# Linear-attention block with residual, then a normalised sigmoid recurrence over the sequence

A Trainium2 kernel in raw Bass, and a series of changes to it. Each change is traced through the code, then its result is given.

The kernel walks each image in chunks of 512 tokens. A first pass transposes a chunk, normalises it, forms queries and keys, and accumulates the running softmax sums `Z` and `G`; `mixer` turns these into one matrix `MT` per image, and a second pass applies it, normalises, adds the residual and stores the result to `x1_scratch`. A scan then runs a sigmoid recurrence over 16 blocks of 64 steps on segments of 1024 tokens, with one sweep when a bound on `V` holds and `J` sweeps otherwise. TensorE fills PSUM banks, ScalarE, VectorE and Pool compute on rings of two or four slots, and SP issues most of the DMAs. In the two passes each compute engine's program is a software pipeline whose steps reach back by a lag, and explicit semaphores, most of them counted per chunk through `S.upto(lag)`, order the engines.

## The inputs

The reference program's inputs, by name, type and shape:

~~~text
x: float32 [16, 128, 128, 128]
L0_conv_w_qkv: float32 [384, 128]
L0_conv_w_out: float32 [128, 128]
L0_conv_b_out: float32 [128]
L0_conv_g: float32 [128]
L0_ffn_W: float32 [128, 128]
L0_ffn_V: float32 [128, 128]
L0_ffn_gamma: float32 [128]
L0_ffn_beta: float32 [128]
~~~

## The kernel

This version passes the check below. Parts that the changes do not touch are left out, as marked.

~~~python
import numpy as np
import concourse.bass as bass
from concourse import mybir
from contextlib import ExitStack
F32 = mybir.dt.float32
BF16 = mybir.dt.bfloat16
I32 = mybir.dt.int32
ALU = mybir.AluOpType
ACT = mybir.ActivationFunctionType
AX = mybir.AxisListType.X
C = 128
HEADS = 4
DH = C // HEADS
CH = 512
TL = CH // 128
SEG = 1024
SG = 4
ST = CH // SG
T = 64
GS = 4
NG = T // GS
RING = 2
CONTRACT = 1.01
HEAD = 8
def build(nc, x, w_qkv, w_out, b_out, g, W, V, gamma, beta, out):
    B, _, N = x.shape
    NC = N // CH
    J = N // SEG
    NB = SEG // T
    COLS = B * J
    CC = COLS // 2
    XP = 1
    IPM = SEG // ST
    TOK = B * N
    assert J % SG == 0 and IPM % 4 == 0 and ST % T == 0 and SG % XP == 0 and NB % 2 == 0 and CC * GS <= 512
    assert NC > HEAD and NC % 8 == 0 and B % 2 == 0
    x1_s = nc.dram_tensor("x1_scratch", (NB, C, COLS, T), F32).ap()
    r_s = nc.dram_tensor("r_scratch", (3, NB, XP, T, COLS // XP), BF16).ap()
    x_v = x.rearrange("b c (m s n) -> b c m s n", s=SG, n=SEG)
    with ExitStack() as ctx:
        def sem(name):
            return ctx.enter_context(nc.semaphore(name))
        def sb(name, shape, dt=F32, stack=ctx):
            return stack.enter_context(nc.sbuf_tensor(name, shape, dt))
        bank = [ctx.enter_context(nc.psum_tensor(f"bank{i}", [C, 512], F32)) for i in range(8)]
        ident = sb("ident", [C, C])
        VT = sb("VT", [C, C])
        WzT = sb("WzT", [C, C])
        zbias = sb("zbias", [C, 1])
        r_all = sb("r_all", [C, TOK // C])
        ones = sb("ones", [64, C], BF16)
        y = [sb(f"y{c}", [C, RING, GS, CC]) for c in range(2)]
        y_start = [sb(f"y_start{c}", [C, CC]) for c in range(2)]
        n_sweeps = sb("n_sweeps", [1, 1], I32)
        w_in, ident_ok = sem("w_in"), sem("ident_ok")
        wT_ps, cert = sem("wT_ps"), sem("cert")
        wT_sb, setup, setup_pool, dve_chain = (sem(s) for s in ("wT_sb", "setup", "setup_pool", "dve_chain"))
        x_in = [sem(f"x_in{i}") for i in range(4)]
        xT_ps, x_bn, x_mv, x_var, x_rstd, x_mr, stat, ln = (
            sem(s) for s in ("xT_ps", "x_bn", "x_mv", "x_var", "x_rstd", "x_mr", "stat", "ln"))
        xh_ps, xh_sb, k_ps, kc_max, k_max, ek_sb, ekT_ps, ekT_sb, g_ps, z_upd, g_upd = (
            sem(s) for s in ("xh_ps", "xh_sb", "k_ps", "kc_max", "k_max", "ek_sb", "ekT_ps", "ekT_sb", "g_ps", "z_upd", "g_upd"))
        q_ps, q_max, q_sub, q_exp, q_tot, q_rec, q_nrm, qh_ps, qh_sb = (
            sem(s) for s in ("q_ps", "q_max", "q_sub", "q_exp", "q_tot", "q_rec", "q_nrm", "qh_ps", "qh_sb"))
        img_init, img_rz, gs_sb, gT_ps, gT_sb, ctx_ps, ctx_sb, m_ps, m_sb = (
            sem(s) for s in ("img_init", "img_rz", "gs_sb", "gT_ps", "gT_sb", "ctx_ps", "ctx_sb", "m_ps", "m_sb"))
        x2_in = [sem(f"x2_in{i}") for i in range(4)]
        q_in = [sem(f"q_in{i}") for i in range(4)]
        o_ps, o_sq, o_sum, o_var, o_rstd, o_nrm, on_ps, x1_sb, x1T_ps, s_bn, s_mv, s_var, s_rstd, gram_ps, s_kept, thT_sb = (
            sem(s) for s in ("o_ps", "o_sq", "o_sum", "o_var", "o_rstd", "o_nrm", "on_ps", "x1_sb", "x1T_ps", "s_bn", "s_mv", "s_var",
                             "s_rstd", "gram_ps", "s_kept", "thT_sb"))
        W_mid = sem("W_mid")
        x1_st = [sem(f"x1_st{i}") for i in range(4)]
        r_perm, r_split, r_st = (sem(s) for s in ("r_perm", "r_split", "r_st"))
        bn_c, bn_ps, bn_var, bn_veps, bn_rstd, bn_w, bn_wps, bn_done = (
            sem(s) for s in ("bn_c", "bn_ps", "bn_var", "bn_veps", "bn_rstd", "bn_w", "bn_wps", "bn_done"))
        settled = {e.engine: sem(f"settled_{n}") for n, e in (("sp", nc.sync), ("pool", nc.gpsimd), ("dve", nc.vector))}
        r_in = [sem(f"r_in{p}") for p in range(2)]
        x1_in = [sem(f"x1_in{p}") for p in range(2)]
        out_st = [sem(f"out_st{p}") for p in range(2)]
        start_ok = [sem(f"start_ok{c}") for c in range(2)]
        r_ps = [sem(f"r_ps{c}") for c in range(2)]
        th_ok = [sem(f"th_ok{c}") for c in range(2)]
        z_done = [sem(f"z_done{c}") for c in range(2)]
        pre_ps = [sem(f"pre_ps{c}") for c in range(2)]
        y_sb = [sem(f"y_sb{c}") for c in range(2)]
        slot_free = [sem(f"slot_free{c}") for c in range(2)]
        a = ExitStack()
        def sa(name, shape, dt=F32):
            return sb(name, shape, dt, a)
# ... lines 91 to 99 left out
        WT = sa("WT", [C, C])
# ... lines 101 to 103 left out
        cert_row = sa("cert_row", [1, 4])
        minus_half = sa("minus_half", [C, TL])
        veps = sa("veps", [C, 3, TL])
        zeros = sa("zeros", [C, C + 1])
        rP = sa("rP", [C, IPM, COLS])
        rS = sa("rS", [C, 3, IPM, COLS], BF16)
        cov = sa("cov", [C, C + 1])
        Wz = sa("Wz", [C, C])
        xin = sa("xin", [C, 4, CH])
        bn6 = sa("bn6", [C, TL, 6])
        mv = sa("mv", [C, 2, TL, 2])
        rstd = sa("rstd", [C, 2, TL])
        nmr = sa("nmr", [C, 2, TL])
        mr = sa("mr", [C, TL])
        xhT = sa("xhT", [C, 4, TL, C])
        xh = sa("xh", [C, 2, CH])
        nmax = sa("nmax", [C, 2])
        ncmax = sa("ncmax", [C, 1])
        alpha = sa("alpha", [C, 4])
        zc = sa("zc", [C, 4])
        Z = sa("Z", [C, 1])
        G = sa("G", [C, C])
        Gs = sa("Gs", [C, C])
        GT = sa("GT", [C, C])
        ctxT = sa("ctxT", [C, C])
        MT = sa("MT", [C, C])
        ek = sa("ek", [C, 2, CH])
        ekT = sa("ekT", [C, 2, CH])
        q_mx = sa("q_mx", [C, TL * HEADS])
# ... lines 133 to 152 left out
        x1T_b = [bank[4], bank[7]]
        def settle(eng):
            eng.sem_inc(settled[eng.engine], 1)
        class Step:
            def __init__(self, b, s, k=None):
                self.b, self.s, self.k = b, s, k
            def has(self, lag):
                if self.k is None:
                    return 0 <= self.s - lag < NC
                assert self.s >= lag
                return True
            def local(self, lag):
                return self.s - lag if self.k is None else self.k * 4 + (self.s - lag)
            def later_image(self):
                return not (isinstance(self.b, int) and self.b == 0)
            def upto(self, lag):
                return self.b * NC + self.local(lag) + 1
            def slot(self, lag, ring):
                return (self.s - lag) % ring
            def in_slot(self, lag, ring):
                c = (self.s - lag) // ring + 1
                return self.b * (NC // ring) + (c if self.k is None else c + self.k * (4 // ring))
        A1_DEPTH, A2_DEPTH = 4, 5
        EARLY = A2_DEPTH - 1
        def images(eng, a1, mixer, a2):
            def loop(b, step):
                with eng.Fori(0, (NC - HEAD) // 4) as k:
                    for s in range(HEAD, HEAD + 4):
                        step(Step(b, s, k))
# ... lines 182 to 200 left out
        def store_r(eng, half):
            dst = r_s.rearrange("e (i k) x t q -> e k t i (x q)", k=ST // T)
            for e in range(3):
                eng.wait_ge(r_split, e + 1)
                for k in range(half, ST // T, 2):
                    eng.dma_start(dst[e, k], rS[k * T:(k + 1) * T, e]).then_inc(r_st, 16)
        a.close()
        x1_t = [sb("x1_t0", [C, COLS, T])]
# ... lines 209 to 217 left out
        SWEEP = NB * NG
        y0 = [yb[:].rearrange("p (x b j) -> p x b j", x=XP, j=J // XP) for yb in y_start]
        def load_x1(sp, blk, p):
            sp.dma_start(x1_t[p][:], x1_s[bass.ds(blk, 1)].rearrange("o c s t -> (o c) s t")).then_inc(x1_in[p], 16)
        def scan_dma(sp):
            def load_r(blk, p):
                sp.dma_start(r_t[r_rows[p]], r_s[:, bass.ds(blk, 1)].rearrange("e o x t q -> e (o x) t q")).then_inc(r_in[p], 16)
            sp.wait_ge(bn_done, 1)
            load_r(NB - 1, 1)
            sweeps = sp.value_load(n_sweeps[0:1, 0:1], min_val=1, max_val=J)
            with sp.Fori(0, sweeps) as w:
                def loads(blk, p, used, stored):
                    if used is not None:
                        for c in range(2):
                            sp.wait_ge(th_ok[c], used)
                            settle(sp)
                    load_r(blk, p)
                    if stored is not None:
                        sp.wait_ge(out_st[p], stored)
                        settle(sp)
                    load_x1(sp, blk, p)
                def store(blk, p):
                    for c in range(2):
                        sp.wait_ge(slot_free[c], w * SWEEP + blk * NG + NG + RING)
                        settle(sp)
                    src = x1_t[p][:].rearrange("c (b j) t -> c b j t", j=J)
                    for b in range(B):
                        sp.dma_start(out_v[bass.ds(blk, 1), :, b].rearrange("o c j t -> (o c) j t"), src[:, b]).then_inc(out_st[p], 16)
                stores = w * (NB // 2)
                loads(0, 0, None, None)
                loads(1, 1, w * SWEEP + NG, None)
                with sp.Fori(0, (NB - 2) // 2) as k:
                    for p in range(2):
                        store(2 * k + p, p)
                        loads(2 * k + 2 + p, p, w * SWEEP + (2 * k + p + 2) * NG, (stores + k + 1) * 16 * B)
                for p in range(2):
                    store(NB - 2 + p, p)
                for p in range(2):
                    sp.wait_ge(out_st[p], (stores + NB // 2) * 16 * B)
                    settle(sp)
        def scan_tensor(pe):
            def block_steps(group, p, loaded, start, ahead):
                def r_piece(g, c):
                    q, h = (p, g) if g < NG else (1 - p, g - NG)
                    if h == 0 and c == 0:
                        pe.wait_ge(r_in[q], 16 * (loaded if q == p else loaded + 1 - p))
                    if not isinstance(group, int) or group + g > 0:
                        pe.wait_ge(th_ok[c], group + g)
                    pe.matmul(r_b[c][:, 0:GS * CC], ones[r_rows[q]], r_t[r_rows[q], :, h * GS:(h + 1) * GS, c * (CC // XP):(c + 1) * (CC // XP)]
                              .rearrange("e x u q -> e u x q"), start=True, stop=True).then_inc(r_ps[c], 1)
                def z_piece(g, u, c):
                    if u == 0:
                        pe.wait_ge(th_ok[c], group + g + 1)
                    i = pe.matmul(z_b[c][g % 2][:, u * CC:(u + 1) * CC], WzT[:], th_t[c][:, g % 2, u, :],
                                  start=(u == 0), stop=False, skip_group_check=True)
                    if u == GS - 1:
                        i.then_inc(z_done[c], 1)
# ... lines 275 to 313 left out
        def scan_scalar(act):
            def block_steps(group, used):
                for g in range(NG):
                    for u in range(GS):
                        for c in range(2):
                            act.wait_ge(pre_ps[c], (group + g) * GS + u + 1)
                            if u == 0 and used is not None:
                                act.wait_ge(slot_free[c], used + g + 1)
                            act.activation(y[c][:, g % RING, u, :], z_b[c][g % 2][:, u * CC:(u + 1) * CC], ACT.Sigmoid,
                                           bias=zbias[:]).then_inc(y_sb[c], 1)
            act.wait_ge(bn_done, 1)
            block_steps(0, None)
# ... lines 326 to 329 left out
        def scan_vector(dve):
            def block_steps(group, p, loaded, first, ahead):
                def scale(g, c):
                    q, h = (p, g) if g < NG else (1 - p, g - NG)
                    if h == 0 and c == 0:
                        dve.wait_ge(x1_in[q], 16 * (loaded if q == p else loaded + 1 - p))
                    dve.wait_ge(r_ps[c], group + g + 1)
                    if not isinstance(group, int) or group + g > 1:
                        dve.wait_ge(z_done[c], group + g - 1)
                    dve.tensor_tensor(th_t[c][:, g % 2].rearrange("p u (x q) -> p u x q", x=XP),
                                      x1_t[q][:, c * CC:(c + 1) * CC, h * GS:(h + 1) * GS].rearrange("p (q x) u -> p u x q", x=XP),
                                      r_b[c][:, 0:GS * CC].rearrange("p (u x q) -> p u x q", u=GS, x=XP),
                                      ALU.mult).then_inc(th_ok[c], 1)
                if first:
                    for g in range(2):
# ... lines 345 to 372 left out
        def scan_pool(pool):
            def block_adds(group, p):
                for g in range(NG):
                    for c in range(2):
                        pool.wait_ge(y_sb[c], (group + g + 1) * GS)
                        dst = x1_t[p][:, c * CC:(c + 1) * CC, g * GS:(g + 1) * GS].rearrange("p (q x) u -> p q x u", x=XP)
                        pool.tensor_tensor(dst, dst, y[c][:, g % RING, :, :].rearrange("p u (x q) -> p q x u", x=XP),
                                           ALU.add).then_inc(slot_free[c], 1)
            sweeps = pool.value_load(n_sweeps[0:1, 0:1], min_val=1, max_val=J)
            with pool.Fori(0, sweeps) as w:
# ... lines 383 to 388 left out
        def _(sp):
            sp.dma_start(wqkv_in[:], w_qkv.rearrange("(a p) c -> p a c", p=C)).then_inc(w_in, 16)
            sp.dma_start(wout_in[:], w_out).then_inc(w_in, 16)
            sp.dma_start(W_in[:], W).then_inc(w_in, 16)
# ... lines 393 to 397 left out
            def chunk(b, m, i):
                n = i % IPM * ST
                return x_v[b, :, bass.ds(m + i // IPM, 1), :, n:n + ST].rearrange("c o s n -> c (o s) n")
            def load_a1(b, m, i):
                sp.dma_start(xin[:, i % 4, :].rearrange("c (s n) -> c s n", n=ST), chunk(b, m, i)).then_inc(x_in[i % 4], 16)
            def load_x2(b, m, i):
                sp.dma_start(x2in[:, i % 4, :].rearrange("c (s n) -> c s n", n=ST), chunk(b, m, i)).then_inc(x2_in[i % 4], 16)
            def load_q(m, i):
                sp.dma_start(qin[:, i % 4, :], q_image[:, bass.ds((IPM * m + i) * CH, CH)]).then_inc(q_in[i % 4], 16)
            def store_x1(b, m, i):
                nb = ST // T
                sp.wait_ge(x1_sb, b * NC + IPM * m + i + 1)
                src = x1o[:, i % 4, :].rearrange("c (s k t) -> c k s t", k=nb, t=T)
                for k in range(nb):
                    sp.dma_start(x1_s[i * nb + k, :, bass.ds(b * J + SG * m, SG), :], src[:, k]).then_inc(x1_st[i % 4], 16)
            def one_image(b, first, last):
                E = NC // IPM
                L = NC // 4
                def turn1(m, i):
                    sp.wait_ge(xT_ps, b * NC + IPM * m + i + 1)
                    load_a1(b, m, i + 4)
                with sp.Fori(0, E - 1) as m:
                    for i in range(IPM):
                        turn1(m, i)
                for i in range(IPM - 4):
                    turn1(E - 1, i)
                for i in range(4):
                    load_x2(b, 0, i)
                if not first:
                    for u in range(4):
                        sp.wait_ge(x1_st[u], b * L * 16 * (ST // T))
                        settle(sp)
                sp.wait_ge(qh_sb, (b + 1) * NC)
                settle(sp)
                for i in range(4):
                    load_q(0, i)
                if not last:
                    for i in range(4):
                        load_a1(b + 1, 0, i)
                def turn2(m, i, ahead=True):
                    if ahead:
                        sp.wait_ge(o_ps, b * NC + IPM * m + i + 1)
                        load_q(m, i + 4)
                    store_x1(b, m, i)
                    if ahead:
                        load_x2(b, m, i + 4)
                with sp.Fori(0, E - 1) as m:
                    for i in range(IPM):
                        turn2(m, i)
                for i in range(IPM):
                    turn2(E - 1, i, ahead=i < IPM - 4)
            for i in range(4):
                load_a1(0, 0, i)
            one_image(0, True, B == 1)
            if B > 2:
                with sp.Fori(1, B - 1) as b:
                    one_image(b, False, False)
            one_image(B - 1, False, True)
            for u in range(4):
                sp.wait_ge(x1_st[u], B * NC * 4 * (ST // T))
            sp.wait_ge(gram_ps, B * NC)
            load_x1(sp, NB - 1, 1)
            store_r(sp, 0)
            sp.wait_ge(r_st, 3 * (ST // T) * 16)
            scan_dma(sp)
        @block.tensor
        def _(pe):
            pe.wait_ge(w_in, 8 * 16)
            pe.wait_ge(ident_ok, 1)
            srcs = [wqkv_in[:, 0, :], wqkv_in[:, 1, :], wqkv_in[:, 2, :], wout_in[:]]
            for i, s in enumerate(srcs):
                pe.transpose(bank[1][:, i * C:(i + 1) * C], s, ident[:]).then_inc(wT_ps, 1)
            pe.wait_ge(W_mid, 1)
            for i, s in enumerate([W_in[:], V_in[:]]):
                pe.transpose(bank[2][:, i * C:(i + 1) * C], s, ident[:]).then_inc(wT_ps, 1)
            pe.wait_ge(wT_sb, 6)
            pe.matmul(bank[3][:, 0:C], VT[:], VT[:], start=True, stop=True).then_inc(wT_ps, 1)
            pe.wait_ge(cert, 1)
            pe.transpose(bank[3][0:1, C:2 * C], small[:, 0:1], ident[:]).then_inc(wT_ps, 1)
            pe.matmul(gram[:, 0:C + 1], zeros[:, 0:C], zeros[:], start=True, stop=False, skip_group_check=True)
            pe.wait_ge(setup, 1)
            def step(S):
                if S.has(0):
                    pe.wait_ge(x_in[S.slot(0, 4)], 16 * S.in_slot(0, 4))
                    if S.has(2):
                        pe.wait_ge(ln, S.upto(2))
                    elif S.later_image():
                        pe.wait_ge(o_nrm, S.b * NC)
                    for t in range(TL):
                        i = pe.transpose(xT_b[S.slot(0, 2)][:, t * C:(t + 1) * C], xin[:, S.slot(0, 4), t * C:(t + 1) * C], ident[:])
                    i.then_inc(xT_ps, 1)
                if S.has(2):
                    pe.wait_ge(xh_sb, S.upto(2))
                    if S.has(3):
                        pe.wait_ge(ek_sb, S.upto(3))
                    elif S.later_image():
                        pe.wait_ge(thT_sb, S.b * NC - 1)
                    pe.matmul(k_b[:], WkT[:], xh[:, S.slot(2, 2), :], start=True, stop=True).then_inc(k_ps, 1)
                if S.has(4):
                    pe.wait_ge(q_nrm, S.upto(4))
                    pe.wait_ge(g_upd, S.upto(4))
                    for t in range(TL):
                        i = pe.transpose(tr_b[:, t * C:(t + 1) * C], qhT[:, S.slot(4, 2), t * C:(t + 1) * C], ident[:])
                    i.then_inc(qh_ps, 1)
                if S.has(2):
                    if S.has(3):
                        pe.wait_ge(q_sub, S.upto(3))
                    for t in range(TL):
                        i = pe.matmul(q_b[:, t * C:(t + 1) * C], xh[:, S.slot(2, 2), t * C:(t + 1) * C], WqT[:], start=True, stop=True)
                    i.then_inc(q_ps, 1)
                if S.has(1):
                    pe.wait_ge(ln, S.upto(1))
                    if S.has(2):
                        pe.wait_ge(xh_sb, S.upto(2))
                    elif S.later_image():
                        pe.wait_ge(x1_sb, S.b * NC)
                    for t in range(TL):
                        i = pe.transpose(xh_b[:, t * C:(t + 1) * C], xhT[:, S.slot(1, 4), t, :], ident[:])
                    i.then_inc(xh_ps, 1)
                if S.has(3):
                    pe.wait_ge(ekT_sb, S.upto(3))
                    if S.has(4):
                        pe.wait_ge(qh_sb, S.upto(4))
                    for t in range(TL):
                        i = pe.matmul(tr_b[:, 0:C], ekT[:, S.slot(3, 2), t * C:(t + 1) * C], xhT[:, S.slot(3, 4), t, :],
                                      start=(t == 0), stop=(t == TL - 1))
                    i.then_inc(g_ps, 1)
                if S.has(2):
                    pe.wait_ge(ek_sb, S.upto(2))
                    if S.has(3):
                        pe.wait_ge(ekT_sb, S.upto(3))
                    elif S.later_image():
                        pe.wait_ge(thT_sb, S.b * NC)
                    for t in range(TL):
                        i = pe.transpose(ekT_b[:, t * C:(t + 1) * C], ek[:, S.slot(2, 2), t * C:(t + 1) * C], ident[:])
                    i.then_inc(ekT_ps, 1)
            def mixer(b):
                pe.wait_ge(qh_sb, (b + 1) * NC)
                pe.wait_ge(q_sub, (b + 1) * NC)
                pe.wait_ge(ekT_sb, (b + 1) * NC)
                pe.wait_ge(gs_sb, b + 1)
                pe.transpose(tr_b[:, 0:C], Gs[:], ident[:]).then_inc(gT_ps, 1)
                pe.wait_ge(gT_sb, b + 1)
                pe.matmul(tr_b[:, C:2 * C], WvT[:], GT[:], start=True, stop=True).then_inc(ctx_ps, 1)
                pe.wait_ge(ctx_sb, b + 1)
                pe.matmul(tr_b[:, 0:C], ctxT[:], WoT[:], start=True, stop=True).then_inc(m_ps, 1)
                pe.wait_ge(m_sb, b + 1)
            def step2(S):
                if S.has(0):
# ... lines 547 to 549 left out
                    for t in range(TL):
                        i = pe.matmul(o_b[S.slot(0, 2)][:, t * C:(t + 1) * C], qin[:, S.slot(0, 4), t * C:(t + 1) * C], MT[:],
                                      start=True, stop=True)
                    i.then_inc(o_ps, 1)
                if S.has(2):
                    pe.wait_ge(o_nrm, S.upto(2))
# ... lines 556 to 576 left out
            pe.wait_ge(bn_w, 1)
            pe.transpose(bank[2][:, 0:C], Wz[:], ident[:]).then_inc(bn_wps, 1)
            pe.wait_ge(bn_done, 1)
            scan_tensor(pe)
        @block.scalar
        def _(act):
            act.wait_ge(wT_ps, 6)
            for i, d in enumerate([WqT[:], WkT[:], WvT[:], WoT[:]]):
                act.copy(d, bank[1][:, i * C:(i + 1) * C]).then_inc(wT_sb, 1)
            for i, d in enumerate([WT[:], VT[:]]):
                act.copy(d, bank[2][:, i * C:(i + 1) * C]).then_inc(wT_sb, 1)
            def step(S):
                if S.has(1):
                    act.wait_ge(stat, S.upto(1))
                    if S.has(5):
                        act.wait_ge(g_ps, S.upto(5))
                    p = S.slot(1, 2)
                    for t in range(TL):
                        i = act.activation(xhT[:, S.slot(1, 4), t, :], xT_b[p][:, t * C:(t + 1) * C], ACT.Identity,
                                           bias=nmr[:, p, t:t + 1], scale=rstd[:, p, t:t + 1])
                    i.then_inc(ln, 1)
                if S.has(3):
                    act.wait_ge(q_sub, S.upto(3))
                    act.activation(qs[:, S.slot(3, 4), :], qs[:, S.slot(3, 4), :], ACT.Exp).then_inc(q_exp, 1)
                if S.has(3):
                    act.wait_ge(ekT_ps, S.upto(3))
                    if S.has(5):
                        act.wait_ge(g_ps, S.upto(5))
                    act.copy(ekT[:, S.slot(3, 2), :], ekT_b[:]).then_inc(ekT_sb, 1)
                if S.has(4):
                    act.wait_ge(qh_ps, S.upto(4))
                    act.copy(q_image[:, bass.ds(S.local(4) * CH, CH)], tr_b[:]).then_inc(qh_sb, 1)
                if S.has(2):
                    act.wait_ge(k_max, S.upto(2))
                    if S.has(6):
                        act.wait_ge(g_upd, S.upto(6))
                    a4, p = S.slot(2, 4), S.slot(2, 2)
                    act.activation(alpha[:, a4:a4 + 1], nmax[:, 1 - p:2 - p], ACT.Exp, bias=nmax[:, p:p + 1], scale=-1.0)
                    if S.has(4):
                        act.wait_ge(ekT_ps, S.upto(4))
                    act.activation(ek[:, p, :], k_b[:], ACT.Exp, bias=nmax[:, p:p + 1],
                                   accum_out=zc[:, a4:a4 + 1]).then_inc(ek_sb, 1)
                if S.has(1):
                    act.wait_ge(xh_ps, S.upto(1))
                    if S.has(3):
                        act.wait_ge(q_ps, S.upto(3))
                    act.copy(xh[:, S.slot(1, 2), :], xh_b[:]).then_inc(xh_sb, 1)
            def mixer(b):
                act.wait_ge(gT_ps, b + 1)
                act.copy(GT[:], tr_b[:, 0:C]).then_inc(gT_sb, 1)
            def step2(S):
                if S.has(5):
# ... lines 629 to 635 left out
                if S.has(0):
                    p = S.slot(0, 2)
                    act.wait_ge(o_ps, S.upto(0))
                    if S.has(2):
                        act.wait_ge(o_sum, S.upto(2))
# ... lines 641 to 654 left out
        def _(pool):
            pool.memset(minus_half[:], -0.5)
            pool.memset(ident[:], 0.0).then_inc(setup_pool, 1)
            pool.wait_ge(setup_pool, 1)
            pool.affine_select(out=ident[:], in_=ident[:], compare_op=ALU.not_equal, fill=1.0, base=0,
                               pattern=[[-1, C]], channel_multiplier=1).then_inc(ident_ok, 1)
            def step(S):
                if S.has(0):
                    p = S.slot(0, 2)
                    pool.wait_ge(x_mv, S.upto(0))
                    settle(pool)
                    pool.tensor_scalar(veps[:, 0, :], mv[:, p, :, 1], 1e-6, None, ALU.add).then_inc(x_var, 1)
                    if S.has(2):
                        pool.wait_ge(ln, S.upto(2))
                    pool.wait_ge(x_var, S.upto(0))
                    pool.tensor_tensor(rstd[:, p, :], veps[:, 0, :], minus_half[:], ALU.pow).then_inc(x_rstd, 1)
                    pool.wait_ge(x_rstd, S.upto(0))
                    pool.tensor_tensor(mr[:], mv[:, p, :, 0], rstd[:, p, :], ALU.mult).then_inc(x_mr, 1)
                    pool.wait_ge(x_mr, S.upto(0))
                    settle(pool)
                    pool.tensor_scalar(nmr[:, p, :], mr[:], -1.0, None, ALU.mult).then_inc(stat, 1)
                if S.has(3):
                    pool.wait_ge(q_rec, S.upto(3))
                    if S.has(5):
                        pool.wait_ge(qh_ps, S.upto(5))
                    pool.tensor_tensor(qhT[:, S.slot(3, 2), :].rearrange("q (h d) -> q h d", d=DH),
                                       qs[:, S.slot(3, 4), :].rearrange("q (h d) -> q h d", d=DH),
                                       q_inv[:, S.slot(3, 2), :].unsqueeze(2).to_broadcast([C, TL * HEADS, DH]),
                                       ALU.mult).then_inc(q_nrm, 1)
            def mixer(b):
                pass
            def step2(S):
                if S.has(4):
# ... lines 688 to 691 left out
                    settle(pool)
                    pool.tensor_scalar(veps[:, 2, :], smv[:, p, :, 1], 1e-5, None, ALU.add).then_inc(s_var, 1)
                    if S.has(6):
                        pool.wait_ge(thT_sb, S.upto(6))
# ... lines 696 to 698 left out
                if S.has(0):
# ... lines 700 to 703 left out
                    settle(pool)
                    pool.tensor_scalar(veps[:, 1, :], ssq[:, p, :], 1.0 / C, 1e-5, ALU.mult, ALU.add).then_inc(o_var, 1)
                    if S.has(2):
                        pool.wait_ge(o_nrm, S.upto(2))
# ... lines 708 to 710 left out
            pool.wait_ge(bn_var, 1)
            pool.tensor_scalar(small[:, 13:14], small[:, 9:10], 1e-5, None, ALU.add).then_inc(bn_veps, 1)
            pool.wait_ge(bn_veps, 1)
            pool.tensor_tensor(small[:, 10:11], small[:, 13:14], minus_half[:, 0:1], ALU.pow).then_inc(bn_rstd, 1)
# ... lines 715 to 717 left out
        def _(dve):
            step_n = [0]
            def chain(ins):
                step_n[0] += 1
                ins.then_inc(dve_chain, 1)
                dve.wait_ge(dve_chain, step_n[0])
            chain(dve.memset(head_mask[:], 0.0))
            for h in range(HEADS):
                dve.memset(head_mask[h * DH:(h + 1) * DH, h * DH:(h + 1) * DH], 1.0)
            dve.memset(zeros[:], 0.0)
            dve.memset(ones[:], 1.0)
            chain(dve.memset(thT[:, :, :, C:C + 1], 1.0))
            dve.wait_ge(w_in, 8 * 16)
            chain(dve.tensor_reduce(small[:, 3:4], b_rows[:], AX, ALU.add))
            chain(dve.tensor_scalar(small[:, 4:5], small[:, 3:4], 1.0 / C, None, ALU.mult))
            chain(dve.tensor_scalar(bias_rows[:], b_rows[:], small[:, 4:5], 1.0 / HEADS, ALU.subtract, ALU.mult))
            chain(dve.tensor_reduce(small[:, 14:15], W_in[:], AX, ALU.add))
            chain(dve.tensor_scalar(small[:, 15:16], small[:, 14:15], 1.0 / C, None, ALU.mult))
            dve.tensor_scalar(W_in[:], W_in[:], small[:, 15:16], None, ALU.subtract).then_inc(W_mid, 1)
            dve.wait_ge(W_mid, 1)
            dve.wait_ge(wT_sb, 6)
            chain(dve.tensor_reduce(small[:, 1:2], WoT[:], AX, ALU.add))
            chain(dve.tensor_scalar(small[:, 2:3], small[:, 1:2], 1.0 / C, None, ALU.mult))
            chain(dve.tensor_scalar(WoT[:], WoT[:], small[:, 2:3], None, ALU.subtract))
            dve.wait_ge(wT_ps, 7)
            dve.tensor_reduce(small[:, 0:1], bank[3][:, 0:C], AX, ALU.add, apply_absolute_value=True).then_inc(cert, 1)
            dve.wait_ge(wT_ps, 8)
            chain(dve.tensor_reduce(cert_row[:, 0:1], bank[3][0:1, C:2 * C], AX, ALU.max))
            chain(dve.tensor_scalar(cert_row[:, 1:2], cert_row[:, 0:1], CONTRACT, None, ALU.is_le))
            dve.tensor_scalar(n_sweeps[:], cert_row[:, 1:2], float(1 - J), float(J), ALU.mult, ALU.add).then_inc(setup, 1)
            def step(S):
                if S.s == 0 and S.k is None:
# ... lines 750 to 752 left out
                if S.has(0):
                    p = S.slot(0, 2)
                    dve.wait_ge(xT_ps, S.upto(0))
                    if S.has(1):
                        dve.wait_ge(x_mv, S.upto(1))
                    for t in range(TL):
                        i = dve.bn_stats(bn6[:, t, :], xT_b[p][:, t * C:(t + 1) * C])
                    i.then_inc(x_bn, 1)
                if S.has(2):
                    p = S.slot(2, 2)
                    dve.wait_ge(k_ps, S.upto(2))
                    if S.has(3):
                        dve.wait_ge(k_max, S.upto(3))
                    dve.tensor_reduce(ncmax[:], k_b[:], AX, ALU.max, negate=True).then_inc(kc_max, 1)
                if S.has(0):
                    p = S.slot(0, 2)
                    if S.has(2):
                        dve.wait_ge(stat, S.upto(2))
                    dve.wait_ge(x_bn, S.upto(0))
                    settle(dve)
                    for t in range(TL):
                        i = dve.bn_aggr(mv[:, p, t, :], bn6[:, t, :])
                    i.then_inc(x_mv, 1)
                if S.has(2):
                    p = S.slot(2, 2)
                    dve.wait_ge(kc_max, S.upto(2))
                    if S.has(3):
                        dve.wait_ge(ek_sb, S.upto(3))
                    else:
                        dve.wait_ge(img_init, 3 * S.b + 3)
                    dve.tensor_tensor(nmax[:, p:p + 1], nmax[:, 1 - p:2 - p], ncmax[:], ALU.min).then_inc(k_max, 1)
                if S.has(3):
                    a4 = S.slot(3, 4)
                    dve.wait_ge(q_exp, S.upto(3))
                    if S.has(4):
                        dve.wait_ge(q_rec, S.upto(4))
                    dve.tensor_reduce(q_sum[:], qs[:, a4, :].rearrange("q (h d) -> q h d", d=DH), AX, ALU.add).then_inc(q_tot, 1)
                    dve.wait_ge(ek_sb, S.upto(3))
                    if S.has(4):
                        dve.wait_ge(z_upd, S.upto(4))
                    dve.scalar_tensor_tensor(Z[:], Z[:], alpha[:, a4:a4 + 1], zc[:, a4:a4 + 1],
                                             ALU.mult, ALU.add).then_inc(z_upd, 1)
                    dve.wait_ge(q_tot, S.upto(3))
                    if S.has(5):
                        dve.wait_ge(q_nrm, S.upto(5))
                    dve.reciprocal(q_inv[:, S.slot(3, 2), :], q_sum[:]).then_inc(q_rec, 1)
                if S.has(2):
# ... lines 800 to 802 left out
                    qv = q_b[:].rearrange("q (h d) -> q h d", d=DH)
                    dve.tensor_reduce(q_mx[:], qv, AX, ALU.max).then_inc(q_max, 1)
                if S.has(3):
                    dve.wait_ge(g_ps, S.upto(3))
                    if S.has(4):
                        dve.wait_ge(g_upd, S.upto(4))
                    dve.scalar_tensor_tensor(G[:], G[:], alpha[:, a4:a4 + 1], tr_b[:, 0:C],
                                             ALU.mult, ALU.add).then_inc(g_upd, 1)
                if S.has(2):
                    dve.wait_ge(q_max, S.upto(2))
                    if S.has(6):
                        dve.wait_ge(q_nrm, S.upto(6))
                    dve.tensor_tensor(qs[:, S.slot(2, 4), :].rearrange("q (h d) -> q h d", d=DH), qv,
                                      q_mx[:].unsqueeze(2).to_broadcast([C, TL * HEADS, DH]), ALU.subtract).then_inc(q_sub, 1)
            def mixer(b):
                dve.wait_ge(z_upd, (b + 1) * NC)
                dve.reciprocal(small[:, 5:6], Z[:]).then_inc(img_rz, 1)
                dve.wait_ge(img_rz, b + 1)
                dve.wait_ge(g_upd, (b + 1) * NC)
                dve.tensor_scalar(Gs[:], G[:], small[:, 5:6], DH ** -0.5 / N, ALU.mult, ALU.mult).then_inc(gs_sb, 1)
                dve.wait_ge(ctx_ps, b + 1)
                dve.tensor_tensor(ctxT[:], tr_b[:, C:2 * C], head_mask[:], ALU.mult).then_inc(ctx_sb, 1)
                dve.wait_ge(m_ps, b + 1)
                dve.tensor_tensor(MT[:], tr_b[:, 0:C], bias_rows[:], ALU.add).then_inc(m_sb, 1)
            def step2(S):
                if S.has(2):
# ... lines 829 to 831 left out
                    if S.has(6):
                        dve.wait_ge(x1T_ps, S.upto(6))
                        dve.wait_ge(x1_st[u], 16 * (ST // T) * S.in_slot(6, 4))
                    dve.scalar_tensor_tensor(x1o[:, u, :], on_b[:], cols_in[:, 2:3], x2in[:, u, :], ALU.mult, ALU.add).then_inc(x1_sb, 1)
                if S.has(0):
                    p = S.slot(0, 2)
                    dve.wait_ge(o_sq, S.upto(0))
                    if S.has(2):
                        dve.wait_ge(o_var, S.upto(2))
                    dve.tensor_reduce(ssq[:, p, :], sq[:, p, :].rearrange("n (t c) -> n t c", c=C), AX, ALU.add).then_inc(o_sum, 1)
                if S.has(3):
                    p = S.slot(3, 2)
# ... lines 844 to 862 left out
            images(dve, step, mixer, step2)
            dve.wait_ge(s_kept, B * NC)
            r_from = r_all[:].rearrange("p (q i s) -> p i q s", i=IPM, s=SG)
            r_to = rP[:].rearrange("p i (q s) -> p i q s", s=SG)
            for i in range(IPM):
                dve.tensor_copy(r_to[:, i], r_from[:, i]).then_inc(r_perm, 1)
            dve.wait_ge(r_perm, IPM)
            for e in range(3):
                dve.tensor_copy(rS[:, e], rP[:]).then_inc(r_split, 1)
                dve.wait_ge(r_split, e + 1)
                if e < 2:
                    chain(dve.tensor_tensor(rP[:], rP[:], rS[:, e], ALU.subtract))
            dve.wait_ge(gram_ps, B * NC)
            dve.tensor_scalar(cov[:], gram[:, 0:C + 1], 1.0 / TOK, None, ALU.mult).then_inc(bn_c, 1)
            dve.wait_ge(bn_ps, 1)
            chain(dve.tensor_tensor(tmp[:], bank[1][:, 0:C], W_in[:], ALU.mult))
            chain(dve.tensor_reduce(small[:, 6:7], tmp[:], AX, ALU.add))
            chain(dve.tensor_copy(small[:, 7:8], bank[1][:, C:C + 1]))
            chain(dve.tensor_tensor(small[:, 8:9], small[:, 7:8], small[:, 7:8], ALU.mult))
            dve.tensor_tensor(small[:, 9:10], small[:, 6:7], small[:, 8:9], ALU.subtract).then_inc(bn_var, 1)
            dve.wait_ge(bn_rstd, 1)
            chain(dve.tensor_tensor(small[:, 11:12], small[:, 10:11], cols_in[:, 0:1], ALU.mult))
            dve.tensor_scalar(Wz[:], W_in[:], small[:, 11:12], None, ALU.mult).then_inc(bn_w, 1)
            chain(dve.tensor_tensor(small[:, 12:13], small[:, 7:8], small[:, 11:12], ALU.mult))
            chain(dve.tensor_tensor(zbias[:], cols_in[:, 1:2], small[:, 12:13], ALU.subtract))
# ... lines 888 to 890 left out
_INS = ["x", "L0_conv_w_qkv", "L0_conv_w_out", "L0_conv_g", "L0_conv_b_out", "L0_ffn_W", "L0_ffn_V", "L0_ffn_gamma", "L0_ffn_beta"]
def program(nc, shapes):
    t = {n: nc.dram_tensor(f"in_{n}", s, F32, kind="ExternalInput").ap() for n, s in shapes.items()}
    out = nc.dram_tensor("out", shapes["x"], F32, kind="ExternalOutput").ap()
    build(nc, t["x"].rearrange("b c h w -> b c (h w)"), t["L0_conv_w_qkv"], t["L0_conv_w_out"], t["L0_conv_b_out"],
          t["L0_conv_g"], t["L0_ffn_W"], t["L0_ffn_V"], t["L0_ffn_gamma"], t["L0_ffn_beta"],
          out.rearrange("b c h w -> b c (h w)"))
def kernel(**inputs):
    import concourse.bacc as bacc
    from concourse.bass_utils import run_bass_kernel_spmd
    nc = bacc.Bacc("TRN2", target_bir_lowering=False, num_devices=1)
    arrays = {n: np.ascontiguousarray(inputs[n]) for n in _INS}
    program(nc, {n: arrays[n].shape for n in _INS})
    r = run_bass_kernel_spmd(nc, [{f"in_{n}": arrays[n] for n in _INS}], core_ids=[0])
    return r.results[0]["out"]
~~~

## The check

Each version is built for the chip and then run in the instruction-level simulator with its race detector on. The run must end, and the outputs must be finite and agree with the reference within bounds. A version can fail by a data race (a PSUM bank conflict among them), a semaphore race, a deadlock, NaN or inf, wrong values, a read of memory that it has not written, or a refusal by the build. The simulator fills memory that was never written with NaN and refuses most reads of bytes that still belong to an earlier tile.

## Change 1, to the kernel above

~~~diff
--- before.py
+++ after.py
@@ -56,8 +56,8 @@
         wT_ps, cert = sem("wT_ps"), sem("cert")
         wT_sb, setup, setup_pool, dve_chain = (sem(s) for s in ("wT_sb", "setup", "setup_pool", "dve_chain"))
         x_in = [sem(f"x_in{i}") for i in range(4)]
-        xT_ps, x_bn, x_mv, x_var, x_rstd, x_mr, stat, ln = (
-            sem(s) for s in ("xT_ps", "x_bn", "x_mv", "x_var", "x_rstd", "x_mr", "stat", "ln"))
+        xT_ps, xT_sb, x_bn, x_mv, x_var, x_rstd, ln = (
+            sem(s) for s in ("xT_ps", "xT_sb", "x_bn", "x_mv", "x_var", "x_rstd", "ln"))
         xh_ps, xh_sb, k_ps, kc_max, k_max, ek_sb, ekT_ps, ekT_sb, g_ps, z_upd, g_upd = (
             sem(s) for s in ("xh_ps", "xh_sb", "k_ps", "kc_max", "k_max", "ek_sb", "ekT_ps", "ekT_sb", "g_ps", "z_upd", "g_upd"))
         q_ps, q_max, q_sub, q_exp, q_tot, q_rec, q_nrm, qh_ps, qh_sb = (
@@ -69,7 +69,7 @@
         o_ps, o_sq, o_sum, o_var, o_rstd, o_nrm, on_ps, x1_sb, x1T_ps, s_bn, s_mv, s_var, s_rstd, gram_ps, s_kept, thT_sb = (
             sem(s) for s in ("o_ps", "o_sq", "o_sum", "o_var", "o_rstd", "o_nrm", "on_ps", "x1_sb", "x1T_ps", "s_bn", "s_mv", "s_var",
                              "s_rstd", "gram_ps", "s_kept", "thT_sb"))
-        W_mid = sem("W_mid")
+        W_mid, qkv_mid = sem("W_mid"), sem("qkv_mid")
         x1_st = [sem(f"x1_st{i}") for i in range(4)]
         r_perm, r_split, r_st = (sem(s) for s in ("r_perm", "r_split", "r_st"))
         bn_c, bn_ps, bn_var, bn_veps, bn_rstd, bn_w, bn_wps, bn_done = (
@@ -113,8 +113,8 @@
         bn6 = sa("bn6", [C, TL, 6])
         mv = sa("mv", [C, 2, TL, 2])
         rstd = sa("rstd", [C, 2, TL])
-        nmr = sa("nmr", [C, 2, TL])
-        mr = sa("mr", [C, TL])
+        w_mean = sa("w_mean", [C, 3])
+        xTs = sa("xTs", [C, 2, CH])
         xhT = sa("xhT", [C, 4, TL, C])
         xh = sa("xh", [C, 2, CH])
         nmax = sa("nmax", [C, 2])
@@ -464,6 +464,7 @@
         def _(pe):
             pe.wait_ge(w_in, 8 * 16)
             pe.wait_ge(ident_ok, 1)
+            pe.wait_ge(qkv_mid, 1)
             srcs = [wqkv_in[:, 0, :], wqkv_in[:, 1, :], wqkv_in[:, 2, :], wout_in[:]]
             for i, s in enumerate(srcs):
                 pe.transpose(bank[1][:, i * C:(i + 1) * C], s, ident[:]).then_inc(wT_ps, 1)
@@ -480,7 +481,8 @@
                 if S.has(0):
                     pe.wait_ge(x_in[S.slot(0, 4)], 16 * S.in_slot(0, 4))
                     if S.has(2):
-                        pe.wait_ge(ln, S.upto(2))
+                        pe.wait_ge(xT_sb, S.upto(2))
+                        pe.wait_ge(x_bn, S.upto(2))
                     elif S.later_image():
                         pe.wait_ge(o_nrm, S.b * NC)
                     for t in range(TL):
@@ -586,15 +588,11 @@
             for i, d in enumerate([WT[:], VT[:]]):
                 act.copy(d, bank[2][:, i * C:(i + 1) * C]).then_inc(wT_sb, 1)
             def step(S):
-                if S.has(1):
-                    act.wait_ge(stat, S.upto(1))
-                    if S.has(5):
-                        act.wait_ge(g_ps, S.upto(5))
-                    p = S.slot(1, 2)
-                    for t in range(TL):
-                        i = act.activation(xhT[:, S.slot(1, 4), t, :], xT_b[p][:, t * C:(t + 1) * C], ACT.Identity,
-                                           bias=nmr[:, p, t:t + 1], scale=rstd[:, p, t:t + 1])
-                    i.then_inc(ln, 1)
+                if S.has(0):
+                    act.wait_ge(xT_ps, S.upto(0))
+                    if S.has(2):
+                        act.wait_ge(ln, S.upto(2))
+                    act.copy(xTs[:, S.slot(0, 2), :], xT_b[S.slot(0, 2)][:]).then_inc(xT_sb, 1)
                 if S.has(3):
                     act.wait_ge(q_sub, S.upto(3))
                     act.activation(qs[:, S.slot(3, 4), :], qs[:, S.slot(3, 4), :], ACT.Exp).then_inc(q_exp, 1)
@@ -664,15 +662,16 @@
                     pool.wait_ge(x_mv, S.upto(0))
                     settle(pool)
                     pool.tensor_scalar(veps[:, 0, :], mv[:, p, :, 1], 1e-6, None, ALU.add).then_inc(x_var, 1)
-                    if S.has(2):
-                        pool.wait_ge(ln, S.upto(2))
+                    if S.has(1):
+                        pool.wait_ge(ln, S.upto(1))
                     pool.wait_ge(x_var, S.upto(0))
                     pool.tensor_tensor(rstd[:, p, :], veps[:, 0, :], minus_half[:], ALU.pow).then_inc(x_rstd, 1)
                     pool.wait_ge(x_rstd, S.upto(0))
-                    pool.tensor_tensor(mr[:], mv[:, p, :, 0], rstd[:, p, :], ALU.mult).then_inc(x_mr, 1)
-                    pool.wait_ge(x_mr, S.upto(0))
-                    settle(pool)
-                    pool.tensor_scalar(nmr[:, p, :], mr[:], -1.0, None, ALU.mult).then_inc(stat, 1)
+                    pool.wait_ge(xT_sb, S.upto(0))
+                    if S.has(4):
+                        pool.wait_ge(g_ps, S.upto(4))
+                    pool.tensor_tensor(xhT[:, S.slot(0, 4), :, :], xTs[:, p, :].rearrange("n (t c) -> n t c", c=C),
+                                       rstd[:, p, :].unsqueeze(2).to_broadcast([C, TL, C]), ALU.mult).then_inc(ln, 1)
                 if S.has(3):
                     pool.wait_ge(q_rec, S.upto(3))
                     if S.has(5):
@@ -728,6 +727,9 @@
             dve.memset(ones[:], 1.0)
             chain(dve.memset(thT[:, :, :, C:C + 1], 1.0))
             dve.wait_ge(w_in, 8 * 16)
+            chain(dve.tensor_reduce(w_mean[:], wqkv_in[:], AX, ALU.add))
+            chain(dve.tensor_scalar(w_mean[:], w_mean[:], 1.0 / C, None, ALU.mult))
+            dve.tensor_tensor(wqkv_in[:], wqkv_in[:], w_mean[:].unsqueeze(2).to_broadcast([C, 3, C]), ALU.subtract).then_inc(qkv_mid, 1)
             chain(dve.tensor_reduce(small[:, 3:4], b_rows[:], AX, ALU.add))
             chain(dve.tensor_scalar(small[:, 4:5], small[:, 3:4], 1.0 / C, None, ALU.mult))
             chain(dve.tensor_scalar(bias_rows[:], b_rows[:], small[:, 4:5], 1.0 / HEADS, ALU.subtract, ALU.mult))
@@ -767,7 +769,7 @@
                 if S.has(0):
                     p = S.slot(0, 2)
                     if S.has(2):
-                        dve.wait_ge(stat, S.upto(2))
+                        dve.wait_ge(x_rstd, S.upto(2))
                     dve.wait_ge(x_bn, S.upto(0))
                     settle(dve)
                     for t in range(TL):
~~~

The change has ScalarE copy `xT_b` to `xTs` after `xT_ps`, has Pool scale that copy by `rstd` into `xhT`, and replaces mean subtraction with row-centred `wqkv_in`. Two things are to be checked: whether ScalarE's copy and VectorE's `bn_stats` never access the same `xT_b` bank at the same time, and whether centred weights remove the mean on every path that reads `xhT` or `xh`.

Each chunk's four `pe.transpose` calls fill one bank of `xT_b`: 512 fp32 columns, 2 KiB, on 128 partitions, and the last raises `xT_ps`. VectorE's four `bn_stats` read that bank after `dve.wait_ge(xT_ps, S.upto(0))`. ScalarE's `act.copy` reads all of it after `act.wait_ge(xT_ps, S.upto(0))`. One count releases both readers.

ScalarE's other wait, `ln` at `S.upto(2)`, concerns the chunk two back, and chunk 0 lacks even that. TensorE waits for both `xT_sb` and `x_bn` before refilling, which orders the writer after the readers but not the readers against each other. The Trainium skill's PSUM page counts a ScalarE read beside a VectorE read of one bank and quadrant as a collision that returns wrong data.

The weights are in order. `qkv_mid` holds their transposes until each row has lost its mean, so a per-token constant meets weights that sum to zero over the input channels in `WqT` and `WkT`, and in `WvT` by way of `G`. The bank breaks at the first chunk.

Verdict: it fails with a data race.

Result: the version failed with a data race.

~~~text
PsumBankConflict: PSUM bank conflict (core 0): Activation READ(bank1) and the earlier DVE READ(bank1) both use PSUM bank 1, partitions 0-31, and nothing orders them: the earlier instruction is DVE instruction #31 and engine Activation is only synchronized with DVE instructions through #24. Two engines may not access one 2048-byte PSUM bank within the same 32-partition quadrant at the same time, reads included and whether or not their bytes overlap (here partitions 0-127 on DVE and 0-127 on Activation): the bank is one single-ported RAM per partition and the hardware does not arbitrate. On trn2 the NEFF runs to completion and NRT reports TRAINIUM_NC_ERROR_TYPE_PSUM_COLLISION (NRT_EXEC_COMPLETED_WITH_ERR, code 1004), a colliding read can return corrupted data and a colliding Activation or DVE write is mostly dropped; measured for every pairing of a PE write, an Activation read or write and a DVE read or write in one block, clean across quadrants and across banks. Order the two with a semaphore wait, or put them on different banks. (neuron-cc's scheduler fences such pairs, in a pass concourse does not run; Tile serializes the accesses to each PSUM bank.)
[cut]
~~~

## Change 2, to the kernel above

~~~diff
--- before.py
+++ after.py
@@ -436,16 +436,16 @@
                         load_a1(b + 1, 0, i)
                 def turn2(m, i, ahead=True):
                     if ahead:
-                        sp.wait_ge(o_ps, b * NC + IPM * m + i + 1)
+                        sp.wait_ge(o_ps, b * NC + 8 * m + i + 1)
                         load_q(m, i + 4)
                     store_x1(b, m, i)
                     if ahead:
                         load_x2(b, m, i + 4)
                 with sp.Fori(0, E - 1) as m:
-                    for i in range(IPM):
+                    for i in range(8):
                         turn2(m, i)
-                for i in range(IPM):
-                    turn2(E - 1, i, ahead=i < IPM - 4)
+                for i in range(8):
+                    turn2(E - 1, i, ahead=i < 4)
             for i in range(4):
                 load_a1(0, 0, i)
             one_image(0, True, B == 1)
@@ -454,11 +454,11 @@
                     one_image(b, False, False)
             one_image(B - 1, False, True)
             for u in range(4):
-                sp.wait_ge(x1_st[u], B * NC * 4 * (ST // T))
+                sp.wait_ge(x1_st[u], B * NC * 4)
             sp.wait_ge(gram_ps, B * NC)
             load_x1(sp, NB - 1, 1)
             store_r(sp, 0)
-            sp.wait_ge(r_st, 3 * (ST // T) * 16)
+            sp.wait_ge(r_st, B * 3 * 16)
             scan_dma(sp)
         @block.tensor
         def _(pe):
~~~

The change writes `turn2`'s chunk counts as literals, sets the final `x1_st` wait to `B * NC * 4`, and sets the `r_st` wait to `B * 3 * 16`. Two things are to be checked: whether the `x1_st` threshold covers every store into `x1_s` that `load_x1` reads, and whether the `r_st` threshold equals the total that both halves of `store_r` add.

`ST // T` is 128 // 64 = 2, so each `store_x1` issues two DMAs of 16 on `x1_st[i % 4]`. A slot takes NC/4 chunks per image: 8·NC per image, 8·B·NC in all. The final wait asks for 4·B·NC. `one_image(B - 1, False, True)` already waited for `b * L * 16 * (ST // T)`, which is 8·(B−1)·NC and no smaller for B ≥ 2, so the final wait adds nothing.

VectorE's `x1_st` wait guards an `x1o` slot reused four chunks later; the last four chunks have no such successor. `gram_ps` is TensorE's count, not a landing of data. The last chunk, i = 7 in slot 3, writes with k = 1 to block 7·2+1 = 15, and `load_x1(sp, NB - 1, 1)` reads block 15. Both run on SP's queue, but the Trainium skill's DMA page says one queue does not order a read after an earlier write. This is a race.

The two halves of `store_r` add 96; `B * 3 * 16` equals that only for B = 2, a second fault for any other B, but `load_x1` is issued first. `IPM` is 8, so the literals change nothing.

Verdict: it fails with a data race.

Result: the version failed with a data race.

~~~text
RaceCondition: Single-core race (core 0)
READ(x1_scratch) without proper synchronization with prior op WRITE(x1_scratch) that updates x1_st3 to 4096, but this READ only waited on x1_st3 >= 4064. Both are SDMA packets (numbered per (queue, engine) ring, over the whole run, in the order their producers registered them): prior is packets on HWDGE queue of SP (qSPDynamicHW) engines 0,1,2,3,4,5,6,7,8,9,10,11,12,13,14,15 (#2567 on engine 0); current is packets on HWDGE queue of SP (qSPDynamicHW) engines 0,1,2,3,4,5,6,7,8,9,10,11,12,13,14,15 (#2568 on engine 0): same ring (engine 0), but no packet from #2567 up to (not including) #2568 carr [cut]
[cut]
~~~

## Change 3, to the kernel above

~~~diff
--- before.py
+++ after.py
@@ -56,8 +56,8 @@
         wT_ps, cert = sem("wT_ps"), sem("cert")
         wT_sb, setup, setup_pool, dve_chain = (sem(s) for s in ("wT_sb", "setup", "setup_pool", "dve_chain"))
         x_in = [sem(f"x_in{i}") for i in range(4)]
-        xT_ps, x_bn, x_mv, x_var, x_rstd, x_mr, stat, ln = (
-            sem(s) for s in ("xT_ps", "x_bn", "x_mv", "x_var", "x_rstd", "x_mr", "stat", "ln"))
+        xT_ps, xT_sb, x_bn, x_mv, x_var, x_rstd, ln = (
+            sem(s) for s in ("xT_ps", "xT_sb", "x_bn", "x_mv", "x_var", "x_rstd", "ln"))
         xh_ps, xh_sb, k_ps, kc_max, k_max, ek_sb, ekT_ps, ekT_sb, g_ps, z_upd, g_upd = (
             sem(s) for s in ("xh_ps", "xh_sb", "k_ps", "kc_max", "k_max", "ek_sb", "ekT_ps", "ekT_sb", "g_ps", "z_upd", "g_upd"))
         q_ps, q_max, q_sub, q_exp, q_tot, q_rec, q_nrm, qh_ps, qh_sb = (
@@ -69,7 +69,7 @@
         o_ps, o_sq, o_sum, o_var, o_rstd, o_nrm, on_ps, x1_sb, x1T_ps, s_bn, s_mv, s_var, s_rstd, gram_ps, s_kept, thT_sb = (
             sem(s) for s in ("o_ps", "o_sq", "o_sum", "o_var", "o_rstd", "o_nrm", "on_ps", "x1_sb", "x1T_ps", "s_bn", "s_mv", "s_var",
                              "s_rstd", "gram_ps", "s_kept", "thT_sb"))
-        W_mid = sem("W_mid")
+        W_mid, qkv_mid = sem("W_mid"), sem("qkv_mid")
         x1_st = [sem(f"x1_st{i}") for i in range(4)]
         r_perm, r_split, r_st = (sem(s) for s in ("r_perm", "r_split", "r_st"))
         bn_c, bn_ps, bn_var, bn_veps, bn_rstd, bn_w, bn_wps, bn_done = (
@@ -113,8 +113,8 @@
         bn6 = sa("bn6", [C, TL, 6])
         mv = sa("mv", [C, 2, TL, 2])
         rstd = sa("rstd", [C, 2, TL])
-        nmr = sa("nmr", [C, 2, TL])
-        mr = sa("mr", [C, TL])
+        w_mean = sa("w_mean", [C, 3])
+        xTs = sa("xTs", [C, 2, CH])
         xhT = sa("xhT", [C, 4, TL, C])
         xh = sa("xh", [C, 2, CH])
         nmax = sa("nmax", [C, 2])
@@ -464,6 +464,7 @@
         def _(pe):
             pe.wait_ge(w_in, 8 * 16)
             pe.wait_ge(ident_ok, 1)
+            pe.wait_ge(qkv_mid, 1)
             srcs = [wqkv_in[:, 0, :], wqkv_in[:, 1, :], wqkv_in[:, 2, :], wout_in[:]]
             for i, s in enumerate(srcs):
                 pe.transpose(bank[1][:, i * C:(i + 1) * C], s, ident[:]).then_inc(wT_ps, 1)
@@ -480,7 +481,7 @@
                 if S.has(0):
                     pe.wait_ge(x_in[S.slot(0, 4)], 16 * S.in_slot(0, 4))
                     if S.has(2):
-                        pe.wait_ge(ln, S.upto(2))
+                        pe.wait_ge(xT_sb, S.upto(2))
                     elif S.later_image():
                         pe.wait_ge(o_nrm, S.b * NC)
                     for t in range(TL):
@@ -586,15 +587,11 @@
             for i, d in enumerate([WT[:], VT[:]]):
                 act.copy(d, bank[2][:, i * C:(i + 1) * C]).then_inc(wT_sb, 1)
             def step(S):
-                if S.has(1):
-                    act.wait_ge(stat, S.upto(1))
-                    if S.has(5):
-                        act.wait_ge(g_ps, S.upto(5))
-                    p = S.slot(1, 2)
-                    for t in range(TL):
-                        i = act.activation(xhT[:, S.slot(1, 4), t, :], xT_b[p][:, t * C:(t + 1) * C], ACT.Identity,
-                                           bias=nmr[:, p, t:t + 1], scale=rstd[:, p, t:t + 1])
-                    i.then_inc(ln, 1)
+                if S.has(0):
+                    act.wait_ge(x_bn, S.upto(0))
+                    if S.has(2):
+                        act.wait_ge(ln, S.upto(2))
+                    act.copy(xTs[:, S.slot(0, 2), :], xT_b[S.slot(0, 2)][:]).then_inc(xT_sb, 1)
                 if S.has(3):
                     act.wait_ge(q_sub, S.upto(3))
                     act.activation(qs[:, S.slot(3, 4), :], qs[:, S.slot(3, 4), :], ACT.Exp).then_inc(q_exp, 1)
@@ -669,10 +666,11 @@
                     pool.wait_ge(x_var, S.upto(0))
                     pool.tensor_tensor(rstd[:, p, :], veps[:, 0, :], minus_half[:], ALU.pow).then_inc(x_rstd, 1)
                     pool.wait_ge(x_rstd, S.upto(0))
-                    pool.tensor_tensor(mr[:], mv[:, p, :, 0], rstd[:, p, :], ALU.mult).then_inc(x_mr, 1)
-                    pool.wait_ge(x_mr, S.upto(0))
-                    settle(pool)
-                    pool.tensor_scalar(nmr[:, p, :], mr[:], -1.0, None, ALU.mult).then_inc(stat, 1)
+                    pool.wait_ge(xT_sb, S.upto(0))
+                    if S.has(4):
+                        pool.wait_ge(g_ps, S.upto(4))
+                    pool.tensor_tensor(xhT[:, S.slot(0, 4), :, :], xTs[:, p, :].rearrange("n (t c) -> n t c", c=C),
+                                       rstd[:, p, :].unsqueeze(2).to_broadcast([C, TL, C]), ALU.mult).then_inc(ln, 1)
                 if S.has(3):
                     pool.wait_ge(q_rec, S.upto(3))
                     if S.has(5):
@@ -728,6 +726,9 @@
             dve.memset(ones[:], 1.0)
             chain(dve.memset(thT[:, :, :, C:C + 1], 1.0))
             dve.wait_ge(w_in, 8 * 16)
+            chain(dve.tensor_reduce(w_mean[:], wqkv_in[:], AX, ALU.add))
+            chain(dve.tensor_scalar(w_mean[:], w_mean[:], 1.0 / C, None, ALU.mult))
+            dve.tensor_tensor(wqkv_in[:], wqkv_in[:], w_mean[:].unsqueeze(2).to_broadcast([C, 3, C]), ALU.subtract).then_inc(qkv_mid, 1)
             chain(dve.tensor_reduce(small[:, 3:4], b_rows[:], AX, ALU.add))
             chain(dve.tensor_scalar(small[:, 4:5], small[:, 3:4], 1.0 / C, None, ALU.mult))
             chain(dve.tensor_scalar(bias_rows[:], b_rows[:], small[:, 4:5], 1.0 / HEADS, ALU.subtract, ALU.mult))
@@ -767,7 +768,7 @@
                 if S.has(0):
                     p = S.slot(0, 2)
                     if S.has(2):
-                        dve.wait_ge(stat, S.upto(2))
+                        dve.wait_ge(x_rstd, S.upto(2))
                     dve.wait_ge(x_bn, S.upto(0))
                     settle(dve)
                     for t in range(TL):
~~~

The change has ScalarE copy `xT_b` to `xTs` after `x_bn`, has Pool scale it by `rstd` into `xhT`, and centres `wqkv_in` instead of the data. Two things are to be checked: whether `xT_sb` alone orders new transposes into `xT_b` after both `bn_stats` and the copy, and whether `g_ps` at `S.upto(4)` covers all reads of the `xhT` slot Pool overwrites.

ScalarE's copy of chunk n waits for `x_bn` of n, raised on the last of VectorE's four `bn_stats` in a strict FIFO, and then raises `xT_sb`. TensorE refills slot n % 2 after `xT_sb` of n−2, the slot's previous chunk. That copy finished, and the statistics finished before it, so one count covers both readers. Between images, TensorE's `mixer` waits for `qh_sb` at `(b + 1) * NC`, which ScalarE raises after all the copies of that image.

`xhT` has four slots, and slot n % 4 held n−4. TensorE reads it at lag 1 for transposes and at lag 3 for the matmuls that raise `g_ps`. The Trainium skill's TensorE page states that matmuls complete in program order, and a transpose is one, so `g_ps` of n−4 covers both. Those matmuls precede chunk n's transposes, which Pool has awaited through `x_mv`; the wait closes no circle.

`qkv_mid` puts the weight transposes after centring. Rows of `wqkv_in` summing to zero cancel the token mean in the products with `WqT`, `WkT` and, through `G`, `WvT`.

Verdict: it passes the check.

Result: the version passed the check.

## Change 4, on top of change 3

~~~diff
--- before.py
+++ after.py
@@ -464,7 +464,6 @@
         def _(pe):
             pe.wait_ge(w_in, 8 * 16)
             pe.wait_ge(ident_ok, 1)
-            pe.wait_ge(qkv_mid, 1)
             srcs = [wqkv_in[:, 0, :], wqkv_in[:, 1, :], wqkv_in[:, 2, :], wout_in[:]]
             for i, s in enumerate(srcs):
                 pe.transpose(bank[1][:, i * C:(i + 1) * C], s, ident[:]).then_inc(wT_ps, 1)
@@ -661,8 +660,8 @@
                     pool.wait_ge(x_mv, S.upto(0))
                     settle(pool)
                     pool.tensor_scalar(veps[:, 0, :], mv[:, p, :, 1], 1e-6, None, ALU.add).then_inc(x_var, 1)
-                    if S.has(2):
-                        pool.wait_ge(ln, S.upto(2))
+                    if S.has(1):
+                        pool.wait_ge(ln, S.upto(1))
                     pool.wait_ge(x_var, S.upto(0))
                     pool.tensor_tensor(rstd[:, p, :], veps[:, 0, :], minus_half[:], ALU.pow).then_inc(x_rstd, 1)
                     pool.wait_ge(x_rstd, S.upto(0))
~~~

The change removes TensorE's wait on `qkv_mid` before the weight transposes and moves Pool's `ln` wait from two chunks back to one. Two things are to be checked: whether Pool's `ln` wait at `S.upto(1)` is always reachable and protects the reused `rstd` slot, and whether the remaining waits order the transposes of `wqkv_in` after VectorE's in-place centring.

In the version it starts from, `ln` is raised by Pool's own product into `xhT`, the last instruction of each `S.has(0)` block. At chunk n the new count is b·NC+n, raised by the product for n−1. That product was issued in Pool's preceding step, after its own waits for `x_rstd`, `xT_sb` and `g_ps` had passed. `rstd` slot n % 2 was last read by the product for n−2, one count lower. This wait is reachable and protects the slot.

VectorE waits for `w_in` at 128, computes `w_mean` in two chained instructions, then subtracts into `wqkv_in` in place and raises `qkv_mid`. TensorE's transposes of `wqkv_in[:, 0, :]` and its two siblings now stand behind `w_in` at 128 and `ident_ok`, which Pool raises without VectorE. The weights can therefore be read while VectorE is still reducing.

Nothing orders the other direction: VectorE's wait for `wT_sb` comes after the subtraction. `bank[1]` can receive uncentred or half-centred rows, while `xhT` keeps its mean. The read and the in-place write of `wqkv_in` race.

Verdict: it fails with a data race.

Result: the version failed with a data race.

~~~text
RaceCondition: Single-core race (core 0)
WRITE(wqkv_in) without proper synchronization with prior op READ(wqkv_in) which is PE instruction #1, but this WRITE is only synchronized with PE instructions through #0.
Prior Instruction I-1713 :  PE Matmult wait:S[ident_ok]>=1 out=[dt.float32@bank1_set:[[512, 128], [1, 128]]] in=[dt.float32@ident_set:[[128, 128], [1, 128]], dt.float32@wqkv_in_set:[[384, 128], [1, 128]]] start_tensor_calc=True stop_tensor_calc=True is_transpose=True tile_size=(128, 128) tile_position=(0, 0)  update:S[wT_ps]++1
Current Instruction I-9625 : DVE TensorTensor wait:S[dve_chain]>=4 out=[dt.float32@wqkv_in_set:[[384, 128], [1, 384]]] in=[dt.float32@wqkv_in_set:[[384, 128], [1, 384]], dt.float32@w_mean_set:[[3, 128], [1, 3], [0, 128]]] op=AluOpType.subtract  update:S[qkv_mid]++1
~~~
